# A change to a kernel

A Trainium2 kernel in Tile. Each change is traced through the code before it is run; then its result is given, and at the end why.

## The inputs

From the reference program:

~~~python
kernel_name = 'mk_gnn_preln_d4_gnn_r16_e114c2'
~~~

The reference program's inputs, by name, type and shape:

~~~text
x: float32 [6250, 128]
src: int32 [100000]
dst: int32 [100000]
edge_attr_128: float32 [100000, 128]
edge_attr_3: float32 [100000, 3]
edge_weight: float32 [100000]
L0_gnn_W_self: float32 [128, 128]
L0_gnn_W_neigh: float32 [128, 128]
L0_gnn_bias: float32 [128]
L1_gnn_W1: float32 [128, 128]
L1_gnn_b1: float32 [128]
L1_gnn_W2: float32 [128, 128]
L1_gnn_b2: float32 [128]
L1_gnn_W3: float32 [128, 128]
L1_gnn_b3: float32 [128]
L2_gnn_W_agg: float32 [3, 128, 128]
L2_gnn_W_root: float32 [3, 128, 128]
L2_gnn_b: float32 [3, 128]
L3_gnn_W1: float32 [128, 128]
L3_gnn_as1: float32 [128]
L3_gnn_ad1: float32 [128]
L3_gnn_We1: float32 [3, 128]
L3_gnn_ae1: float32 [128]
L3_gnn_b1: float32 [128]
L3_gnn_g1: float32 [128]
L3_gnn_be1: float32 [128]
L3_gnn_W2: float32 [128, 128]
L3_gnn_as2: float32 [128]
L3_gnn_ad2: float32 [128]
L3_gnn_We2: float32 [3, 128]
L3_gnn_ae2: float32 [128]
L3_gnn_b2: float32 [128]
L3_gnn_g2: float32 [128]
L3_gnn_be2: float32 [128]
L3_gnn_W3: float32 [128, 128]
L3_gnn_as3: float32 [128]
L3_gnn_ad3: float32 [128]
L3_gnn_We3: float32 [3, 128]
L3_gnn_ae3: float32 [128]
L3_gnn_b3: float32 [128]
L3_gnn_g3: float32 [128]
L3_gnn_be3: float32 [128]
~~~

## The kernel

This version passes the check below. Parts that the changes do not touch are left out, as marked.

~~~python
# ... lines 1 to 6 stand in the diff
from concourse._compat import with_exitstack
F32 = mybir.dt.float32
BF16 = mybir.dt.bfloat16
F8 = mybir.dt.float8e4
I32 = mybir.dt.int32
AF = mybir.ActivationFunctionType
OP = mybir.AluOpType
AX = mybir.AxisListType
PSUM = bass.MemoryType.PSUM
DRAM = bass.MemoryType.DRAM
N, D, E = 6250, 128, 100000
P = 125
C = E // P
T = N // P
PS = 112
HI, LO = 98, 64
SKIP = float(1 << 20)
NW, NG, WCAP = 5, 10, 128
# ... lines 25 to 27 left out
P1, C2 = 64, 400
N1, E1 = P1 * T, E - P * C2
R2, T2 = 122, 25
SELF = WCAP - NW
GP, WB = 5, 8
R_MAX = 5.0
@with_exitstack
def kernel_body(ctx: ExitStack, tc: tile.TileContext, a: dict, out: bass.AP):
    nc = tc.nc
    const = ctx.enter_context(tc.tile_pool(name="const", bufs=1))
    dram = ctx.enter_context(tc.tile_pool(name="dram", bufs=1, space=DRAM))
    work = ctx.enter_context(tc.tile_pool(name="work", bufs=2))
    def bulk(dst, src, eng=None):
        eng = eng or nc.sync
        eng.dma_start(dst[0:PS], src[0:PS])
        eng.dma_start(dst[PS:], src[PS:])
    def gather(dst, table, idx):
        nc.gpsimd.indirect_dma_start(
            out=dst, out_offset=None, in_=table,
            in_offset=bass.IndirectOffsetOnAxis(ap=idx, axis=0))
# ... lines 48 to 56 left out
    def tt(o, x, y, op):
        nc.vector.tensor_tensor(o, x, y, op)
# ... lines 59 to 65 left out
    def column(ap):
        return bass.AP(tensor=ap.tensor, offset=ap.offset, ap=[[1, 128], [1, 1]])
    def row(ap):
        return bass.AP(tensor=ap.tensor, offset=ap.offset, ap=[[128, 1], [1, 128]])
    def edges(ap, c0, n, width):
        return bass.AP(tensor=ap.tensor, offset=ap.offset + c0 * width,
                       ap=[[C * width, P], [1, n * width]])
    def nodes(ap, t0, n, width):
        return bass.AP(tensor=ap.tensor, offset=ap.offset + t0 * width,
                       ap=[[T * width, P], [1, n * width]])
# ... lines 76 to 88 left out
    given = edge_pool.enter_context(tc.tile_pool(name="given", bufs=1))
# ... lines 90 to 108 left out
    first = const.tile([P, 1], F32)
# ... lines 110 to 112 left out
    turn = {}
    def in_turn(instructions):
        for ins in instructions:
            ins = ins.ins
            if ins.engine in turn:
                tc.add_manual_dep(ins, turn[ins.engine], mybir.DependencyInfo(
                    mybir.DependencyClass.NoSync, mybir.DependencyReason.DATA), reason="in turn")
            turn[ins.engine] = ins.name
    def transpose(o, i):
        nc.tensor.transpose(o, i, ident[: i.shape[0], : i.shape[0]])
# ... lines 123 to 130 left out
        with tc.tile_pool(name="ord", bufs=1) as pool:
# ... lines 132 to 143 left out
        with tc.tile_pool(name="sort", bufs=1) as pool, tc.tile_pool(name="sort2", bufs=2) as pool2, \
# ... lines 145 to 169 left out
                at = pool.tile([P, HI], F32, name="at")
# ... lines 171 to 193 left out
    se_dram = dram.tile([SE, 2], I32)
# ... lines 195 to 208 left out
        with tc.tile_pool(name="st", bufs=1) as st, tc.tile_pool(name="st2", bufs=2) as st2, \
# ... lines 210 to 291 left out
        with tc.tile_pool(name="me", bufs=1) as pool, tc.tile_pool(name="me_ps", bufs=1, space=PSUM) as ps:
# ... lines 293 to 298 left out
        with tc.tile_pool(name="irr", bufs=1) as pool, tc.tile_pool(name="irr_ps", bufs=1, space=PSUM) as ps:
# ... lines 300 to 319 left out
        with tc.tile_pool(name="nd", bufs=1) as pool, tc.tile_pool(name="nd_ps", bufs=1, space=PSUM) as ps:
# ... lines 321 to 339 left out
    def layer_norm(h_sb, t0, n, at=None, as_power=False, x=None):
        at = t0 if at is None else at
# ... lines 342 to 362 left out
        for c0 in range(0, C, NB):
            rows = pool.tile([P, NB, D], F32, name="rows", bufs=3)
# ... lines 365 to 385 left out
            agg = pool.tile([P, 2, D], F32, name="agg", bufs=4)
# ... lines 387 to 414 left out
        turn = pool.tile([P, C], F32, name="turn")
# ... lines 416 to 426 left out
        nc.scalar.activation(cut, turn, AF.Sin, bias=quarter, scale=-2.0 * math.pi)
# ... lines 428 to 433 left out
        with tc.tile_pool(name="sf", bufs=1) as pool, tc.tile_pool(name="sf_ps", bufs=2, space=PSUM) as ps:
# ... lines 435 to 446 left out
        nc.scalar.dma_start(raw, bass.AP(tensor=ap.tensor, offset=ap.offset, ap=[[0, 3], [1, 128]]))
        part = [pool.tile([3, 128], BF16, name=f"{name}_part{k}") for k in range(3)]
        rows = pool.tile([3, 128], F32, name=name + "_rows")
# ... lines 450 to 478 left out
        for c0 in range(0, C, NB):
            rows = pool.tile([P, NB, D], F32, name="rows", bufs=3)
            ea = pool.tile([P, NB, D], F32, name="ea", bufs=3)
# ... lines 482 to 521 left out
    def filter_in_order(table, hist, src_all, wp, pool, ps, tails):
        NB, HB, DB = 8, 4, 16
        delta = R_MAX / (D - 1)
        fresh, neg_center, w1, w2, _, _ = filter_consts(wp)
# ... lines 526 to 533 left out
        if last_table:
            tc.add_manual_dep(start.ins, last_table[-1].ins.name, mybir.DependencyInfo(
# ... lines 536 to 554 left out
                rows = pool.tile([128, NB, D], F32, name="rows", bufs=4)
                ea = pool.tile([P, NB, D], F32, name="ea", bufs=4)
# ... lines 557 to 600 left out
        steps = C // HB
# ... lines 602 to 632 left out
            agg = pool.tile([128, 2, D], F32, name="agg", bufs=4)
# ... lines 634 to 687 left out
    def save_inv():
        with tc.tile_pool(name="si", bufs=1) as pool, tc.tile_pool(name="si_ps", bufs=1, space=PSUM) as ps:
# ... lines 690 to 694 left out
    def load_inv(g, pool):
        inv = pool.tile([128, NW, P], F32, name="inv")
# ... lines 697 to 703 left out
    def windows(pool, hi_t, id_t):
        with tc.tile_pool(name="wn", bufs=1) as wn, tc.tile_pool(name="wn_ps", bufs=2, space=PSUM) as ps:
            starts = s_raw.rearrange("p (g k) -> p g k", k=NW)
            at = wn.tile([P, NG], F32)
# ... lines 708 to 710 left out
            src = wn.tile([P, NG, WCAP], I32)
            blocks = bass.AP(tensor=a["src"].tensor, offset=a["src"].offset, ap=[[1, E], [1, 1]])
# ... lines 713 to 752 left out
    def build_adj(g, h, flat, pool, ps, hi_t, id_t, slots_b):
        q0, q1 = HALVES[h]
        n_q = q1 - q0
        adj = flat[:, :T * NW * n_q].rearrange("p (l k q) -> p k l q", l=T, k=NW)
# ... lines 757 to 770 left out
    def new_parts(pool, on_act=False):
        parts = pool.tile([128, T, 3, D], BF16, name="parts")
# ... lines 773 to 778 left out
    def split(parts, t0, n, h, pool, bufs=2):
# ... lines 780 to 782 left out
        nc.scalar.activation(parts[:P, t0:t0 + n, 1, :], r, AF.Copy)
        tt(parts[:P, t0:t0 + n, 2, :], r, parts[:P, t0:t0 + n, 1, :], OP.subtract)
    def norm_split(parts, h_t, pool, ps):
        for t0 in range(0, T, NW):
            h = pool.tile([P, NW, D], F32, name="h_norm")
            layer_norm(h, t0, NW, 0)
            split(parts, t0, NW, h, pool)
            turn_rows(h_t, t0, h, ps)
    def product_steps(parts, adj, g, h, agg, inv, ps):
        q0, q1 = HALVES[h]
        n = NW * (q1 - q0)
        o = ps.tile([128, NW * 64], F32, name="o", bufs=2)
        for l in range(T):
            for s in range(3):
                yield nc.tensor.matmul(o[:, :n], lhsT=parts[:, l, s, :], rhs=adj(l), start=(l == 0 and s == 0),
                                       stop=(l == T - 1 and s == 2))
        tt(agg[:, :, q0:q1], o[:, :n].rearrange("f (k q) -> f k q", k=NW), inv[:, :, q0:q1], OP.mult)
    def node_terms(h_t, agg, g, w_agg, w_self, bias, out_t, func, rows, ps):
        on_pe = []
        for k0, k1 in CHUNKS:
            y = ps.tile([128, 3, 128], F32, name="nt", bufs=2).rearrange("f k p -> f (k p)")[:, :(k1 - k0) * P]
            for n, (w, x) in enumerate(((w_self, h_t[:, NW * g + k0:NW * g + k1, :]), (w_agg, agg[:, k0:k1, :]))):
                on_pe.append(nc.tensor.matmul(y, lhsT=w, rhs=x.rearrange("f k p -> f (k p)"), start=n == 0, stop=n == 1))
            nc.scalar.activation(out_t[:, k0:k1, :].rearrange("f k p -> f (k p)"), y, func, bias=bias, scale=1.0)
        yield on_pe
        for k0, k1 in CHUNKS:
            r = ps.tile([128, 3, 128], F32, name="nt", bufs=2)[:P, :k1 - k0, :]
# ... lines 810 to 840 stand in the diff
        pieces = []
        for i in range(2):
# ... lines 843 to 850 stand in the diff
        for i in range(2):
            for h, (q0, q1) in enumerate(HALVES):
# ... lines 853 to 859 stand in the diff
        with tc.tile_pool(name="again", bufs=1) as tmp:
            load_edges(tmp, "dst_i")
            dst_f = tmp.tile([P, C], F32, name="dst_f")
            nc.vector.tensor_copy(dst_f, ed.dst_i)
            find_same(pool, dst_f)
    def regular():
# ... lines 866 to 870 left out
        bulk(x_sb.rearrange("p t f -> p (t f)"), nodes(a["x"], 0, T, D))
        with tc.tile_pool(name="r0", bufs=1) as wp:
# ... lines 873 to 876 left out
            with tc.tile_pool(name="r0w_ps", bufs=1, space=PSUM) as ps:
                w_s = weight_t(wp, ps, "w_s", a["L0_gnn_W_self"])
                w_n = weight_t(wp, ps, "w_n", a["L0_gnn_W_neigh"])
            bias = load(wp, "bias", column(a["L0_gnn_bias"]), [128, 1])
            with tc.tile_pool(name="r0i", bufs=1) as pool:
# ... lines 882 to 884 left out
            parts = new_parts(wp)
            h_t = wp.tile([128, T, P], F32, name="h_t")
            with tc.tile_pool(name="r0s", bufs=2) as pool, tc.tile_pool(name="r0s_ps", bufs=1, space=PSUM) as ps:
                norm_split(parts, h_t, pool, ps)
            with tc.tile_pool(name="r0a", bufs=2) as pool, tc.tile_pool(name="r0p", bufs=1, space=PSUM) as ps:
                def nodes_of(g, agg):
                    t0 = NW * g
                    y_t = pool.tile([128, NW, P], F32, name="y_t")
                    def rows(k0, k1, y):
                        x = x_sb[:, t0 + k0:t0 + k1, :]
                        stt(x, y, 0.0, x, OP.max, OP.add)
                    yield from node_terms(h_t, agg, g, w_n, w_s, bias, y_t, AF.Identity, rows, ps)
                    bulk(nodes(x_after[0], t0, NW, D), x_sb[:, t0:t0 + NW, :].rearrange("p t f -> p (t f)"))
                    h_n = pool.tile([P, NW, D], F32, name="h_n")
                    layer_norm(h_n, t0, NW, 0)
                    bulk(nodes(table[1], t0, NW, D), h_n.rearrange("p t f -> p (t f)"))
                before, follow, agg = iter(()), iter(()), None
                for g in range(NG):
                    for h in range(2):
                        n = NW * (HALVES[h][1] - HALVES[h][0])
                        flat = pool.tile([128, T * NW * 64], F8, name="adj", bufs=3)
# ... lines 906 to 910 left out
                        if h == 0:
                            if g:
                                follow = nodes_of(g - 1, agg)
                            agg = pool.tile([128, NW, P], F32, name="agg")
                            inv = load_inv(g, pool)
# ... lines 916 to 920 left out
        with tc.tile_pool(name="r1w", bufs=1) as wp:
# ... lines 922 to 929 left out
            with tc.tile_pool(name="r1e", bufs=2) as ep, tc.tile_pool(name="r1ep", bufs=1, space=PSUM) as ps:
                filter_in_order(table[1], hist, src_all, wp, ep, ps, tails)
            with tc.tile_pool(name="r1n", bufs=2) as np_, tc.tile_pool(name="r1p", bufs=1, space=PSUM) as ps:
                prod_fix(hist, np_, ps, tails)
        lt = Late(late.enter_context(tc.tile_pool(name="late", bufs=1)))
        h_t = lt.y_t
        with tc.tile_pool(name="r2x", bufs=2) as xp, tc.tile_pool(name="r2w", bufs=1) as wp, \
                tc.tile_pool(name="r2a", bufs=2) as pool, tc.tile_pool(name="r2p", bufs=1, space=PSUM) as ps:
            parts = [new_parts(xp, on_act=True)]
# ... lines 939 to 941 left out
            def nodes_of(i, g, agg):
                t0 = NW * g
                own = h_t[:, t0:t0 + NW, :]
                if i < 2:
                    yield from node_terms(h_t, agg, g, w_a[i], w_r[i], bias[i], own, AF.Relu, lambda k0, k1, y: split(
                        parts[i + 1], t0 + k0, k1 - k0, y, pool), ps)
                    return
                x = pool.tile([P, NW, D], F32, name="x_g")
                bulk(x.rearrange("p t f -> p (t f)"), nodes(x_after[1], t0, NW, D))
                yield from node_terms(h_t, agg, g, w_a[i], w_r[i], bias[i], own, AF.Identity, lambda k0, k1, y: tt(
                    x[:, k0:k1, :], y, x[:, k0:k1, :], OP.add), ps)
                bulk(nodes(x_dram, t0, NW, D), x.rearrange("p t f -> p (t f)"))
                h = pool.tile([P, NW, D], F32, name="h_g", bufs=1)
                layer_norm(h, 0, NW, 0, x=x)
                yield turn_rows(h_t, t0, h, ps)
            def units():
                for i in range(3):
                    if i < 2:
                        parts.append(new_parts(xp))
                    for g in range(NG):
                        inv = load_inv(g, pool)
                        agg = pool.tile([128, NW, P], F32, name="agg")
                        if i == g == 0:
                            first = [product_steps(parts[0], adj, 0, h, agg, inv, ps)
                                     for h, adj in enumerate(read_both(pool))]
                            with tc.tile_pool(name="r1tw", bufs=1) as nw, tc.tile_pool(name="r1t", bufs=2) as np_, \
                                    tc.tile_pool(name="r1tp", bufs=1, space=PSUM) as nps:
                                w3 = load(nw, "w3", a["L1_gnn_W3"], [128, 128])
                                b3 = row_parts(nw, "b3", a["L1_gnn_b3"])
                                for n, on_pe in enumerate(prod_columns(hist, node_row, w3, b3, parts[0], h_t, np_, nps, ps)):
                                    in_turn(on_pe)
                                    if n:
                                        for p in first:
# ... lines 975 to 990 stand in the diff
            for i in range(3):
                attention_split(i, lt)
        late.close()
    W = D + 2
# ... lines 995 to 997 left out
    gtable = [dram.tile([N, W], F32, name=f"gtable{i}") for i in range(3)]
    ghist = dram.tile([E, W], F32, name="ghist")
    x_dram = dram.tile([N, D], F32, name="x_dram")
    hot_dram = [dram.tile([128, 128 * 128], BF16, name=f"hot{g}") for g in range(GP)]
    hot_t_dram = [dram.tile([128, 128 * 128], BF16, name=f"hot_t{g}") for g in range(GP)]
    col_dram = [dram.tile([128, 128 * T], BF16, name=f"col{g}") for g in range(GP)]
    of_dram = [dram.tile([128, NW * WCAP], BF16, name=f"of{g}") for g in range(GP)]
    node_dram = [dram.tile([128, 64 * T * NW], BF16, name=f"node{g}") for g in range(GP)]
    ale_dram = [[dram.tile([128, WCAP], F32, name=f"ale{i}_{g}") for g in range(GP)] for i in range(3)]
    ade_dram = [dram.tile([P * C2, 1], F32, name=f"ade{i}") for i in range(3)]
    part_dram = [dram.tile([128, WCAP], BF16, name=f"part{g}") for g in range(GP)]
    late_hist = dram.tile([P * C2 + 1, W], F32, name="late_hist")
    run_dram = dram.tile([128, T2 * 128], BF16, name="run1")
    first_dram = dram.tile([128, T2 * C2], BF16, name="first1")
    KC = 5
    class Late:
        def __init__(self, pool):
            self.y_t = pool.tile([128, T, P], F32, name="y_t")
            self.src = pool.tile([128, C2], I32, name="l_src")
            self.same = pool.tile([P, C2], F32, name="l_same")
            self.pen = pool.tile([P, C2], F32, name="l_pen")
            self.first = pool.tile([P, 1], I32, name="l_first")
# ... lines 1020 to 1022 left out
            self.end = pool.tile([128, T2], I32, name="l_end")
            self.q = pool.tile([R2, T2], F32, name="l_q")
            self.c = pool.tile([R2, T2], F32, name="l_c")
            self.slot = pool.tile([128, C2], F32, name="l_slot")
            self.id_t = pool.tile([128, GP, 128], F32, name="l_id_t")
            self.vecs = [pool.tile([128, 6], F32, name=f"l_vecs{i}") for i in range(3)]
            self.w_ext = [pool.tile([128, W], F32, name=f"l_w_ext{i}") for i in range(3)]
            self.v = [pool.tile([128, 3], F32, name=f"l_v{i}") for i in range(3)]
            self.e_self = [pool.tile([128, 1], F32, name=f"l_e_self{i}") for i in range(3)]
    def late_run(ap, width):
        return bass.AP(tensor=ap.tensor, offset=ap.offset + E1 * width, ap=[[C2 * width, P], [1, C2 * width]])
    def late_nodes(ap, t0, n, width):
        return bass.AP(tensor=ap.tensor, offset=ap.offset + (N1 + t0) * width, ap=[[T2 * width, R2], [1, n * width]])
    def early_nodes(ap, h, width):
        return bass.AP(tensor=ap.tensor, offset=ap.offset + h * NW * GP * width, ap=[[T * width, P1], [1, NW * GP * width]])
    def floor_div(pool, q, r, x, by):
# ... lines 1039 to 1041 left out
        nc.vector.tensor_copy(q_i, q)
        nc.vector.tensor_copy(q, q_i)
        stt(r, q, -float(by), x, OP.mult, OP.add)
        ts(neg, r, 0.0, OP.is_lt)
# ... lines 1046 to 1078 stand in the diff
            nc.gpsimd.iota(slot_i, pattern=[[1, C2]], base=0, channel_multiplier=0)
            nc.vector.tensor_copy(lt.slot, slot_i)
            nc.vector.memset(lt.src[96:128], 0)
# ... lines 1082 to 1095 stand in the diff
            ts(s_f, nse[:, :, 0], -float(E1), OP.add)
            ts(e_f, nse[:, :, 1], -float(E1), OP.add)
            tt(has_l, e_f, s_f, OP.is_ge)
            floor_div(pool, lt.q, lt.c, s_f, C2)
            off = pool.tile([R2, T2], F32, name="le_off")
            ts(off, has_l, -SKIP, OP.mult, SKIP, OP.add)
            tt(lt.q, lt.q, off, OP.add)
            tt(e_f, e_f, has_l, OP.mult)
# ... lines 1104 to 1127 stand in the diff
            ts(first_l, first, float(C2) / C, OP.mult, float(E1), OP.add)
            inside = pool.tile([P, 2], F32, name="le_in")
            tt(inside[:, 0:1], fse[:, 0:1], first_l, OP.is_lt)
            ts(first_l, first_l, float(C2), OP.add)
            tt(inside[:, 1:2], fse[:, 1:2], first_l, OP.is_lt)
            tt(inside[:, 0:1], inside[:, 0:1], inside[:, 1:2], OP.mult)
# ... lines 1134 to 1153 stand in the diff
                return pool.tile([128, n], F32, name="ee_" + name)
# ... lines 1155 to 1160 stand in the diff
            nc.vector.tensor_copy(rel, nse[:, :, 0])
            ts(rel_end, nse[:, :, 1], 1.0, OP.add)
            nc.vector.tensor_copy(at, rel.rearrange("p (g k) -> p g k", k=NW)[:, :, 0])
            nc.vector.tensor_copy(at_i, at)
            ts(at3_i, at, 3.0, OP.mult)
# ... lines 1166 to 1171 stand in the diff
            own_of = pool.tile([128, NW, NW], BF16, name="ee_own_of")
            own_i = pool.tile([128, NW * NW], I32, name="ee_own_i")
            own_f = f32("own_f", NW * NW)
            nc.gpsimd.iota(own_i, pattern=[[1, NW], [-1, NW]], base=0, channel_multiplier=0)
            nc.vector.tensor_copy(own_f, own_i)
            ts(own_of.rearrange("p k j -> p (k j)"), own_f, 0.0, OP.is_equal)
# ... lines 1178 to 1183 left out
            ts(here[:, 2:3], here[:, 2:3], float(NW * GP), OP.mult)
            lo_i = pool.tile([128, GP * NW], I32, name="ee_lo_i")
            own_lo = f32("own_lo", GP * NW)
            nc.gpsimd.iota(lo_i, pattern=[[1, GP * NW]], base=0, channel_multiplier=0)
            nc.vector.tensor_copy(own_lo, lo_i)
# ... lines 1189 to 1199 stand in the diff
                    n = g * NW + k
                    ts(past, slot, rel[:, n:n + 1], OP.is_ge)
# ... lines 1202 to 1219 stand in the diff
                    ts(ale[:, SELF:], slot[:, 0:NW], 0.0, OP.mult, lt.e_self[i], OP.add)
# ... lines 1221 to 1259 stand in the diff
        with tc.tile_pool(name=f"sw{i}", bufs=1) as wp:
            bias, gamma, beta = (lt.vecs[i][:, k:k + 1] for k in range(3, 6))
            w_ext, e_self = lt.w_ext[i], lt.e_self[i]
            parts = wp.tile([128, 3, T], BF16, name="als_parts")
            late_d = wp.tile([R2, T2], F32, name="late_d")
            early_d = wp.tile([128, GP * NW], F32, name="early_d")
            ade = wp.tile([P, C2], F32, name="ade")
            bulk(ade, bass.AP(tensor=ade_dram[i].tensor, offset=ade_dram[i].offset, ap=[[C2, P], [1, C2]]))
            tails = wp.tile([P, W], F32, name="tails")
            with tc.tile_pool(name=f"sa{i}", bufs=2, side="right") as pool, \
                    tc.tile_pool(name=f"sap{i}", bufs=1, space=PSUM) as ps:
                ald = pool.tile([P, T], F32, name="ald", bufs=1)
                for t0 in range(0, T, 2):
                    y = ps.tile([P, 2, W], F32, name="y", bufs=4)
                    for j in range(2):
                        nc.tensor.matmul(y[:, j, :], lhsT=y_t[:, t0 + j, :], rhs=w_ext, start=True, stop=True)
                    nc.scalar.activation(hst[:, t0:t0 + 2, :D + 1], y[:, :, :D + 1], AF.Copy)
                    nc.vector.tensor_copy(ald[:, t0:t0 + 2], y[:, :, D + 1])
                    if (t0 + 2) % NCK == 0:
                        save_table(table, hst, t0 + 2 - NCK, NCK, W)
                bulk(nodes(own_d, 0, T, 1), ald)
                nc.sync.dma_start(late_d, late_nodes(own_d, 0, T2, 1))
                for h in range(2):
                    nc.sync.dma_start(early_d[h * P1:(h + 1) * P1], early_nodes(own_d, h, 1))
                nc.vector.memset(parts[96:128], 0.0)
# ... lines 1285 to 1292 left out
            with tc.tile_pool(name=f"sm{i}", bufs=2) as pool, tc.tile_pool(name=f"smp{i}", bufs=1, space=PSUM) as ps:
                split_edges(lt, i, table, own_d, bias, parts, early_d, late_d, ade, tails, stats, stats_l, pool, ps)
            with tc.tile_pool(name=f"sb{i}", bufs=2) as pool, tc.tile_pool(name=f"sbp{i}", bufs=2, space=PSUM) as ps:
# ... lines 1296 to 1299 left out
                w0, w1 = N1 / N, 1.0 - N1 / N
# ... lines 1301 to 1324 left out
    def split_edges(lt, i, table, own_d, bias, parts, early_d, late_d, ade, tails, stats, stats_l, pool, ps):
        hst, y_t = lt.hst, lt.y_t
        coef_t = {}
        def source_terms(g, al_s):
            for w0 in range(0, 128, WB):
                hot_t = pool.tile([128, WB, WCAP], BF16, name="hot_t")
                col = pool.tile([128, WB, T], BF16, name="col")
# ... lines 1332 to 1344 left out
        def softmax(g, al_s):
# ... lines 1346 to 1350 left out
            node = pool.tile([128, 2, NW], F32, name="node_w", bufs=1)
# ... lines 1352 to 1386 left out
        def ready(step):
            g, w0 = step // 32, step % 32 * 4
            if w0 % WB == 0:
                lt.hot = pool.tile([128, WB, 128], BF16, name="hot")
# ... lines 1391 to 1424 left out
                all_rows = pool.tile([128, NB, W], F32, name="rows", bufs=3)
# ... lines 1426 to 1464 left out
        def first_terms(al_s):
            XB, HW = 16, 64
            stores = []
            for h in range(2):
                m = pool.tile([128, T, NW, 32], F32, name="m").rearrange("p l k q -> p (l k q)").bitcast(BF16)
                hot_t, col = m[:, :HW * 128], m[:, HW * 128:HW * (128 + T)]
# ... lines 1471 to 1479 left out
            def columns(k):
                col = pool.tile([128, 4, T * NW], F32, name="hot_n", bufs=3)
                col = col.rearrange("p w n -> p (w n)").bitcast(BF16)[:, :KC * C2]
# ... lines 1483 to 1502 left out
            for b in range(8):
                _, hot_t, col = stores[b // 4]
                w0 = b % 4 * XB
# ... lines 1506 to 1527 left out
        traced = nc.cur_bb.bb.instructions
        n0 = len(traced)
        steps = GP * 32
# ... lines 1531 to 1541 left out
        for n, _ in enumerate(soft):
# ... lines 1543 to 1547 left out
        before, m = iter(()), None
        for step in range(steps):
# ... lines 1550 to 1560 left out
            if step + 2 < steps:
                hots.append(ready(step + 2))
            for _ in islice(before, 7):
                pass
            nc.scalar.activation(m[:P, :, :, u * 4:u * 4 + 4].rearrange("p l k q -> p k l q"),
                                 cnt[:P, :, :T * NW].rearrange("p w (k l) -> p k l w", k=NW), AF.Copy)
            if g < GP - 1:
                if s < 20:
                    for _ in islice(terms, 2 if s % 5 < 3 else 1):
                        pass
                else:
                    next(soft, None)
            while done < min(200, 10 + (step + 1) * 1.5):
                next(edges_late)
                done += 1
            if done >= 200:
                for _ in islice(edges_late, 2 if done < 206 else 1):
                    done += 1
            if u == 7:
                for _ in before:
                    pass
                before = product(unit, m)
        for _ in before:
# ... lines 1584 to 1596 stand in the diff
        gather_some(fixed, late_hist, lt.fix, P * C2)
        yield
        m_ps = ps.tile([P, P], F32, name="m_ps", tag="misc")
        transpose(m_ps, tails[:, AL:AL + 1].to_broadcast([P, P]))
# ... lines 1601 to 1616 left out
        carry = ps.tile([P, W], F32, name="carry", tag="misc")
# ... lines 1618 to 1629 left out
        all_agg = pool.tile([128, NK, W], F32, name="agg", tag="rows", bufs=3)
        agg = all_agg[:R2]
# ... lines 1632 to 1635 left out
        for _ in range(3):
# ... lines 1637 to 1674 left out
    def attention_layers(h_sb, arm=""):
        with tc.tile_pool(name=f"gat{arm}", bufs=1) as gp:
# ... lines 1677 to 1687 left out
            with tc.tile_pool(name=f"gat0{arm}", bufs=2) as pool, tc.tile_pool(name=f"gat0p{arm}", bufs=1, space=PSUM) as ps:
# ... lines 1689 to 1700 left out
    def attention(i, y_t, hst, ald, ade, tails, mean3, pen_t, slots, ald_dram, gtable, ghist, arm):
        def par(name):
            return a[f"L3_gnn_{name}{i + 1}"]
        with tc.tile_pool(name=f"gw{arm}{i}", bufs=1) as wp:
            vecs = wp.tile([128, 6], F32, name="vecs")
# ... lines 1706 to 1709 left out
            with tc.tile_pool(name=f"ga{arm}{i}", bufs=2) as pool, tc.tile_pool(name=f"gap{arm}{i}", bufs=1, space=PSUM) as ps:
                w_ext = wp.tile([128, W], F32, name="w_ext")
                nc.scalar.dma_start(w_ext[:, :D], par("W"))
                we = load(wp, "we", par("We"), [3, 128])
# ... lines 1714 to 1720 left out
                we_ps = ps.tile([128, 3], F32, name="we_ps")
# ... lines 1722 to 1756 left out
                    rows = pool.tile([P, NB, W], F32, name="rows", bufs=3)
# ... lines 1758 to 1811 left out
                    agg = pool.tile([P, NCK, W], F32, name="agg")
# ... lines 1813 to 1865 left out
        with tc.tile_pool(name="hg", bufs=1) as hp:
# ... lines 1867 to 1872 left out
        with tc.tile_pool(name="l0w", bufs=1) as wp:
# ... lines 1874 to 1887 left out
        with tc.tile_pool(name="l1w", bufs=1) as wp:
# ... lines 1889 to 1934 left out
        with tc.tile_pool(name="given_g", bufs=1) as pool:
# ... lines 1936 to 1964 left out
~~~

## The check

Each version is built for the chip and then run in the instruction-level simulator with its race detector on. The run must end, and the outputs must be finite and agree with the reference within bounds. A version can fail by a data race, a semaphore race, a deadlock, NaN or inf, wrong values, a read of memory that it has not written, or a refusal by the build. The simulator fills memory that was never written with NaN and refuses most reads of bytes that still belong to an earlier tile. Tile gives a tile its slot at its first write; tiles of one tag take their slots in the order in which the code first writes them, while other ready work may be reordered; a deadlock over slots is found when the kernel is built.

## Change 1, to the kernel above

~~~diff
--- before.py
+++ after.py
@@ -1,6 +1,6 @@
 import math
 from contextlib import ExitStack
-from itertools import islice
+from itertools import chain as chained, islice
 import concourse.bass as bass
 import concourse.tile as tile
 from concourse import mybir
@@ -810,31 +810,57 @@
             on_pe = [nc.tensor.transpose(r[:, k - k0, :], out_t[:, k, :], ident) for k in range(k0, k1)]
             rows(k0, k1, r)
             yield on_pe
-    def woven(units, after=(24, 46, 64, 120)):
-        follow = iter(())
-        for steps, then in units:
-            at = 0
-            for n in after:
-                in_turn(islice(steps, n - at))
-                at = n
-                in_turn(next(follow, ()))
-            in_turn(steps)
-            for piece in follow:
-                in_turn(piece)
+    def woven(units, beside):
+        def none():
+            return iter(())
+        follow, ahead = none(), next(units)
+        traced = nc.cur_bb.bb.instructions
+        n0 = len(traced)
+        while ahead:
+            steps, look, then = ahead
+            ahead = None
+            for at in range(15):
+                for _ in islice(steps, 10 if at < 14 else 11):
+                    pass
+                if at == 0:
+                    ahead = next(units, None)
+                if at in (2, 4, 6, 12):
+                    next(follow, None)
+                if at in (3, 5, 7, 9, 11):
+                    next(beside, None)
+                if 7 <= at < 11:
+                    next(look, None)
+            for _ in steps:
+                pass
+            for _ in follow:
+                pass
             follow = then()
-        for piece in follow:
-            in_turn(piece)
+        for _ in follow:
+            pass
+        for _ in beside:
+            pass
+        chain(traced[n0:])
+    def chain(instructions):
+        last = {}
+        for ins in instructions:
+            if ins.engine in (mybir.EngineType.PE, mybir.EngineType.DVE, mybir.EngineType.Activation):
+                if ins.engine in last:
+                    tc.add_manual_dep(ins, last[ins.engine], mybir.DependencyInfo(
+                        mybir.DependencyClass.NoSync, mybir.DependencyReason.DATA), reason="in turn")
+                last[ins.engine] = ins.name
     few = const.tile([128, 1], F32)
     nc.vector.memset(few, 1.0 - MANY)
     def check_counts(piece, at, pass_, pool):
         if at % 3 != pass_:
             return
+        yield
         n = piece.shape[1] // 4
         for i in range(4):
             over = pool.tile([128, 2000], BF16, name="over", bufs=1)
             sums = pool.tile([128, 1], F32, name="over_sum")
             nc.scalar.activation(over[:, :n], piece[:, i * n:(i + 1) * n], AF.Relu, bias=few, scale=1.0, accum_out=sums)
             tt(many, many, sums, OP.max)
+            yield
     def read_adj(g, h, pool, turn_):
         q0, q1 = HALVES[h]
         n, half_t = NW * (q1 - q0), T // 2
@@ -843,8 +869,10 @@
             piece = pool.tile([128, half_t * NW * 64], F8, name="piece", bufs=4)
             nc.sync.dma_start(piece[:, :half_t * n], adj_dram[g][h][:, i * half_t * n:(i + 1) * half_t * n])
             pieces.append(piece)
-            check_counts(piece[:, :half_t * n], 2 * (2 * g + h) + i, turn_, pool)
-        return lambda l: pieces[l // half_t][:, l % half_t * n:(l % half_t + 1) * n]
+        look = chained(*(check_counts(piece[:, :half_t * n], 2 * (2 * g + h) + i, turn_, pool)
+                         for i, piece in enumerate(pieces)))
+        next(look, None)
+        return look, lambda l: pieces[l // half_t][:, l % half_t * n:(l % half_t + 1) * n]
     def read_both(pool):
         half_t = T // 2
         pieces = {}
@@ -853,7 +881,8 @@
                 n = NW * (q1 - q0)
                 pieces[h, i] = piece = pool.tile([128, half_t * NW * 64], F8, name="piece", bufs=4)
                 nc.sync.dma_start(piece[:, :half_t * n], adj_dram[0][h][:, i * half_t * n:(i + 1) * half_t * n])
-                check_counts(piece[:, :half_t * n], 2 * h + i, 0, pool)
+                for _ in check_counts(piece[:, :half_t * n], 2 * h + i, 0, pool):
+                    pass
         return [lambda l, h=h, n=NW * (q1 - q0): pieces[h, l // half_t][:, l % half_t * n:(l % half_t + 1) * n]
                 for h, (q0, q1) in enumerate(HALVES)]
     def again(pool):
@@ -975,16 +1004,17 @@
                                             in_turn(islice(p, 3 * NW))
                                 for p in first:
                                     in_turn(p)
-                            yield iter(()), lambda: nodes_of(0, 0, agg)
+                            yield iter(()), iter(()), lambda: nodes_of(0, 0, agg)
                             continue
-                        yield product_steps(parts[i], read_adj(g, 0, pool, i), g, 0, agg, inv, ps), lambda: iter(())
-                        yield (product_steps(parts[i], read_adj(g, 1, pool, i), g, 1, agg, inv, ps),
-                               lambda i=i, g=g, agg=agg: nodes_of(i, g, agg))
-                    if i == 0:
-                        attention_weights(lt)
-                        late_edges(lt)
-                        early_edges(lt)
-            woven(units())
+                        for h in range(2):
+                            look, adj = read_adj(g, h, pool, i)
+                            yield (product_steps(parts[i], adj, g, h, agg, inv, ps), look,
+                                   (lambda i=i, g=g, agg=agg: nodes_of(i, g, agg)) if h else lambda: iter(()))
+            def beside():
+                yield from attention_weights(lt)
+                yield from late_edges(lt)
+                yield from early_edges(lt)
+            woven(units(), beside())
         with tc.tile_pool(name="l3", bufs=1) as gp:
             lt.hst = gp.tile([P, T, W], F32, name="hst")
             nc.vector.memset(lt.hst[:, :, ONE], 1.0)
@@ -1046,33 +1076,42 @@
         tt(q, q, neg, OP.subtract)
         stt(r, neg, float(by), r, OP.mult, OP.add)
     def attention_weights(lt):
-        with tc.tile_pool(name="aw", bufs=1) as pool, tc.tile_pool(name="aw_ps", bufs=1, space=PSUM) as ps:
+        with tc.tile_pool(name="aw", bufs=3) as pool, tc.tile_pool(name="aw_ps", bufs=1, space=PSUM) as ps:
+            wes = []
             for i in range(3):
                 def par(name):
                     return a[f"L3_gnn_{name}{i + 1}"]
-                vecs, w_ext, v = lt.vecs[i], lt.w_ext[i], lt.v[i]
                 for k, name in enumerate(("as", "ad", "ae", "b", "g", "be")):
-                    nc.scalar.dma_start(vecs[:, k:k + 1], column(par(name)))
-                nc.scalar.dma_start(w_ext[:, :D], par("W"))
+                    nc.scalar.dma_start(lt.vecs[i][:, k:k + 1], column(par(name)))
+                nc.scalar.dma_start(lt.w_ext[i][:, :D], par("W"))
                 we = pool.tile([3, 128], F32, name="aw_we")
                 nc.scalar.dma_start(we, par("We"))
+                wes.append(we)
+            yield
+            yield
+            for i in range(3):
+                vecs, w_ext, v = lt.vecs[i], lt.w_ext[i], lt.v[i]
                 w_ps = ps.tile([128, 128], F32, name="aw_ps", tag="once")
                 transpose(w_ps, w_ext[:, :D])
                 w_t = pool.tile([128, 128], F32, name="aw_w_t")
                 nc.vector.tensor_copy(w_t, w_ps)
+                yield
                 a_ps = ps.tile([128, 2], F32, name="aw_a_ps", tag="once")
                 nc.tensor.matmul(a_ps, lhsT=w_t, rhs=vecs[:, 0:2], start=True, stop=True)
                 nc.vector.tensor_copy(w_ext[:, D:W], a_ps)
+                yield
                 we_ps = ps.tile([128, 3], F32, name="aw_we_ps", tag="once")
-                transpose(we_ps, we)
+                transpose(we_ps, wes[i])
                 we_t = pool.tile([128, 3], F32, name="aw_we_t")
                 nc.vector.tensor_copy(we_t, we_ps)
+                yield
                 v_ps = ps.tile([128, 3], F32, name="aw_v_ps", tag="once")
                 nc.tensor.matmul(v_ps, lhsT=vecs[:, 2:3].to_broadcast([128, 128]), rhs=we_t, start=True, stop=True)
                 nc.vector.tensor_copy(v, v_ps)
                 mv = pool.tile([128, 3], F32, name="aw_mv")
                 tt(mv, mean_all, v, OP.mult)
                 nc.vector.tensor_reduce(lt.e_self[i], mv, AX.X, OP.add)
+                yield
     def late_edges(lt):
         with tc.tile_pool(name="le", bufs=1) as pool, tc.tile_pool(name="le_ps", bufs=1, space=PSUM) as ps:
             slot_i = pool.tile([128, C2], I32, name="le_slot")
@@ -1082,14 +1121,27 @@
             bulk(lt.src[:P], late_run(a["src"], 1))
             dst_i = pool.tile([P, C2], I32, name="le_dst")
             bulk(dst_i, late_run(a["dst"], 1))
+            nse = pool.tile([R2, T2, 2], I32, name="le_nse")
+            nc.sync.dma_start(nse.rearrange("p t k -> p (t k)"), late_nodes(se_dram, 0, T2, 2))
+            HC = C2 // 2
+            ea3s = []
+            for c0 in range(0, C2, HC):
+                ea3 = pool.tile([P, HC, 3], F32, name="le_ea3", bufs=2)
+                bulk(ea3.rearrange("p c k -> p (c k)"), bass.AP(
+                    tensor=a["edge_attr_3"].tensor, offset=a["edge_attr_3"].offset + (E1 + c0) * 3,
+                    ap=[[C2 * 3, P], [1, HC * 3]]))
+                ea3s.append(ea3)
+            yield
+            yield
             dst_f = pool.tile([P, C2], F32, name="le_dst_f")
             nc.vector.tensor_copy(dst_f, dst_i)
             nc.vector.tensor_copy(lt.first, dst_i[:, 0:1])
             nc.vector.memset(lt.same[:, 0:1], 0.0)
             tt(lt.same[:, 1:C2], dst_f[:, 1:C2], dst_f[:, 0:C2 - 1], OP.is_equal)
             ts(lt.pen, lt.same, BIG, OP.mult, -BIG, OP.add)
-            nse = pool.tile([R2, T2, 2], I32, name="le_nse")
-            nc.sync.dma_start(nse.rearrange("p t k -> p (t k)"), late_nodes(se_dram, 0, T2, 2))
+            fse_i = pool.tile([P, 2], I32, name="le_fse_i")
+            gather(fse_i, se_dram, lt.first)
+            yield
             s_f = pool.tile([R2, T2], F32, name="le_s")
             e_f = pool.tile([R2, T2], F32, name="le_e")
             has_l = pool.tile([R2, T2], F32, name="le_has")
@@ -1104,24 +1156,19 @@
             ts(off, has_l, -float(P * C2), OP.mult, float(P * C2), OP.add)
             nc.vector.memset(lt.end[96:128], P * C2)
             tt(lt.end[:R2], e_f, off, OP.add)
+            yield
             none = pool.tile([1, W], F32, name="le_none")
             nc.vector.memset(none, 0.0)
             nc.vector.memset(none[:, AL:AL + 1], -BIG)
             nc.sync.dma_start(late_hist[P * C2:], none)
-            HC = C2 // 2
-            for c0 in range(0, C2, HC):
-                ea3 = pool.tile([P, HC, 3], F32, name="le_ea3")
-                bulk(ea3.rearrange("p c k -> p (c k)"), bass.AP(
-                    tensor=a["edge_attr_3"].tensor, offset=a["edge_attr_3"].offset + (E1 + c0) * 3,
-                    ap=[[C2 * 3, P], [1, HC * 3]]))
+            for c0, ea3 in zip((0, HC), ea3s):
                 for i in range(3):
-                    ale = pool.tile([P, HC], F32, name="le_ale")
+                    ale = pool.tile([P, HC], F32, name="le_ale", bufs=2)
                     ts(ale, ea3[:, :, 0], lt.v[i][:P, 0:1], OP.mult)
                     for k in range(1, 3):
                         stt(ale, ea3[:, :, k], lt.v[i][:P, k:k + 1], ale, OP.mult, OP.add)
                     bulk(bass.AP(tensor=ade_dram[i].tensor, offset=ade_dram[i].offset + c0, ap=[[C2, P], [1, HC]]), ale)
-            fse_i = pool.tile([P, 2], I32, name="le_fse_i")
-            gather(fse_i, se_dram, lt.first)
+                    yield
             fse = pool.tile([P, 3], F32, name="le_fse")
             nc.vector.tensor_copy(fse[:, 0:2], fse_i)
             first_l = pool.tile([P, 1], F32, name="le_first")
@@ -1134,20 +1181,25 @@
             ts(inside[:, 1:2], inside[:, 0:1], -SKIP, OP.mult, SKIP, OP.add)
             ts(fse[:, 2:3], fse[:, 1:2], -float(E1), OP.add)
             stt(lt.fix, fse[:, 2:3], inside[:, 0:1], inside[:, 1:2], OP.mult, OP.add)
+            yield
             for c0 in range(0, T2, KC):
                 runs = pool.tile([128, KC, 128], BF16, name="le_runs")
                 cols = pool.tile([128, KC, C2], BF16, name="le_cols")
                 nc.vector.memset(runs[96:128], 0.0)
                 nc.vector.memset(cols[96:128], 0.0)
                 for c in range(KC):
+                    if c == 3:
+                        yield
                     ts(runs[:R2, c, :], lt.slot[:R2, :128], lt.q[:, c0 + c:c0 + c + 1], OP.is_equal)
                     ts(cols[:R2, c, :], lt.slot[:R2, :], lt.c[:, c0 + c:c0 + c + 1], OP.is_equal)
                 nc.sync.dma_start(run_dram[:, c0 * 128:(c0 + KC) * 128], runs.rearrange("p c j -> p (c j)"))
                 nc.sync.dma_start(first_dram[:, c0 * C2:(c0 + KC) * C2], cols.rearrange("p c j -> p (c j)"))
+                yield
             row_ps = ps.tile([128, P], F32, name="le_row")
             transpose(row_ps, dst_f[:, C2 - 1:C2].to_broadcast([P, 128]))
             stt(lt.flow_t, row_ps[:P, :], dst_f[:, 0:1], lower[:P, :P], OP.is_equal, OP.mult)
             ts(lt.pen_t, lt.flow_t, BIG, OP.mult, -BIG, OP.add)
+            yield
     def early_edges(lt):
         with tc.tile_pool(name="ee", bufs=1) as pool, tc.tile_pool(name="ee_ps", bufs=1, space=PSUM) as ps:
             def f32(name, n):
@@ -1155,6 +1207,8 @@
             nse = pool.tile([128, GP * NW, 2], I32, name="ee_nse")
             for h in range(2):
                 nc.sync.dma_start(nse[h * P1:(h + 1) * P1].rearrange("p t k -> p (t k)"), early_nodes(se_dram, h, 2))
+            yield
+            yield
             rel, rel_end, at = f32("rel", GP * NW), f32("rel_end", GP * NW), f32("at", GP)
             at_i = pool.tile([128, GP], I32, name="ee_at_i")
             at3_i = pool.tile([128, GP], I32, name="ee_at3_i")
@@ -1166,6 +1220,7 @@
             at_all = at[:, :, None].to_broadcast([128, GP, NW])
             for r in (rel, rel_end):
                 tt(r.rearrange("p (g k) -> p g k", k=NW), r.rearrange("p (g k) -> p g k", k=NW), at_all, OP.subtract)
+            yield
             slot = lt.slot[:, :WCAP]
             slot_b = pool.tile([128, T * NW], BF16, name="ee_slot_b")
             nc.vector.tensor_copy(slot_b, lt.slot[:, :T * NW])
@@ -1189,11 +1244,21 @@
             ts(own_lo, own_lo, here[:, 2:3], OP.add)
             blocks = bass.AP(tensor=a["src"].tensor, offset=a["src"].offset, ap=[[1, E], [1, 1]])
             blocks3 = bass.AP(tensor=a["edge_attr_3"].tensor, offset=a["edge_attr_3"].offset, ap=[[1, 3 * E], [1, 1]])
-            for g in range(GP):
-                src = pool.tile([128, WCAP], I32, name="ee_src")
-                ea = pool.tile([128, WCAP * 3], F32, name="ee_ea")
+            def loads(g):
+                src = pool.tile([128, WCAP], I32, name="ee_src", bufs=1)
+                ea = pool.tile([128, WCAP * 3], F32, name="ee_ea", bufs=1)
                 gather(src, blocks, at_i[:, g:g + 1])
                 gather(ea, blocks3, at3_i[:, g:g + 1])
+                return src, ea
+            def rows_of(g, w0):
+                rows = pool.tile([128, WB * WCAP], BF16, name="ee_rows", bufs=2)
+                nc.sync.dma_start(rows, bass.AP(tensor=part_dram[g].tensor, offset=part_dram[g].offset + w0 * WCAP,
+                                                ap=[[0, 128], [1, WB * WCAP]]))
+                return rows
+            given = loads(0)
+            yield
+            for g in range(GP):
+                src, ea = given
                 of = pool.tile([128, NW, WCAP], BF16, name="ee_of")
                 past, place, valid = f32("past", WCAP), f32("place", WCAP), f32("valid", WCAP)
                 for k in range(NW):
@@ -1202,18 +1267,21 @@
                     stt(of[:, k, :], slot, rel_end[:, n:n + 1], past, OP.is_lt, OP.mult)
                 nc.vector.tensor_copy(of[:, :, SELF:], own_of)
                 nc.sync.dma_start(of_dram[g], of.rearrange("p k j -> p (k j)"))
+                yield
                 nc.vector.tensor_copy(valid, of[:, 0, :])
                 nc.vector.memset(place, 0.0)
                 for k in range(1, NW):
                     tt(valid, valid, of[:, k, :], OP.add)
                     stt(place, of[:, k, :], float(k), place, OP.mult, OP.add)
+                yield
                 s_f, hi, lo = f32("s_f", WCAP), f32("hi", WCAP), f32("lo", WCAP)
                 nc.vector.tensor_copy(s_f, src)
                 floor_div(pool, hi, lo, s_f, T)
                 ts(hi[:, SELF:], slot[:, 0:NW], 0.0, OP.mult, here[:, 1:2], OP.add)
                 nc.vector.tensor_copy(lo[:, SELF:], own_lo[:, g * NW:(g + 1) * NW])
+                yield
                 for i in range(3):
-                    ale, v = f32("ale", WCAP), lt.v[i]
+                    ale, v = pool.tile([128, WCAP], F32, name="ee_ale", bufs=2), lt.v[i]
                     ts(ale, ea.rearrange("p (j k) -> p j k", k=3)[:, :, 0], v[:, 0:1], OP.mult)
                     for k in range(1, 3):
                         stt(ale, ea.rearrange("p (j k) -> p j k", k=3)[:, :, k], v[:, k:k + 1], ale, OP.mult, OP.add)
@@ -1221,39 +1289,46 @@
                     ts(past, valid, BIG, OP.mult, -BIG, OP.add)
                     tt(ale, ale, past, OP.add)
                     nc.sync.dma_start(ale_dram[i][g], ale)
+                    yield
                 ts(valid, valid, -256.0, OP.mult, 256.0, OP.add)
                 tt(hi, hi, valid, OP.add)
                 stt(place, place, float(T), lo, OP.mult, OP.add)
                 hi_b = pool.tile([128, WCAP], BF16, name="ee_hi_b")
                 nc.vector.tensor_copy(hi_b, hi)
                 nc.sync.dma_start(part_dram[g], hi_b)
+                if g + 1 < GP:
+                    given = loads(g + 1)
+                yield
                 hi_t = f32("hi_t", 128)
                 lo_t = pool.tile([128, 128], BF16, name="ee_lo_t")
                 for x, x_t in ((hi, hi_t), (lo, lo_t), (place, lt.id_t[:, g, :])):
                     t_ps = ps.tile([128, 128], F32, name="ee_t")
                     transpose(t_ps, x)
                     nc.vector.tensor_copy(x_t, t_ps)
+                    yield
+                rows = rows_of(g, 0)
                 for w0 in range(0, 128, WB):
-                    hot = pool.tile([128, WB, 128], BF16, name="ee_hot", bufs=1)
+                    hot = pool.tile([128, WB, 128], BF16, name="ee_hot", bufs=2)
                     for w in range(WB):
                         ts(hot[:, w, :], slot_b[:, :128], hi_t[:, w0 + w:w0 + w + 1], OP.is_equal)
                     nc.sync.dma_start(hot_dram[g][:, w0 * 128:(w0 + WB) * 128], hot.rearrange("p w h -> p (w h)"))
-                    node = pool.tile([128, WB // 2, T * NW], BF16, name="ee_node", bufs=1)
+                    col = pool.tile([128, WB, T], BF16, name="ee_col", bufs=2)
+                    tt(col, slot_b[:, None, :T].to_broadcast([128, WB, T]),
+                       lo_t[:, w0:w0 + WB, None].to_broadcast([128, WB, T]), OP.is_equal)
+                    nc.sync.dma_start(col_dram[g][:, w0 * T:(w0 + WB) * T], col.rearrange("p w l -> p (w l)"))
+                    yield
+                    node = pool.tile([128, WB // 2, T * NW], BF16, name="ee_node", bufs=2)
                     for w in range(0, WB, 2):
                         n = w0 + w + 1
                         ts(node[:, w // 2, :], slot_b, lt.id_t[:, g, n:n + 1], OP.is_equal)
                     nc.sync.dma_start(node_dram[g][:, w0 // 2 * T * NW:(w0 + WB) // 2 * T * NW],
                                       node.rearrange("p w n -> p (w n)"))
-                    rows = pool.tile([128, WB * WCAP], BF16, name="ee_rows", bufs=1)
-                    nc.sync.dma_start(rows, bass.AP(tensor=part_dram[g].tensor, offset=part_dram[g].offset + w0 * WCAP,
-                                                    ap=[[0, 128], [1, WB * WCAP]]))
-                    hot_t = pool.tile([128, WB * WCAP], BF16, name="ee_hot_t", bufs=1)
+                    hot_t = pool.tile([128, WB * WCAP], BF16, name="ee_hot_t", bufs=2)
                     ts(hot_t, rows, here[:, 0:1], OP.is_equal)
                     nc.sync.dma_start(hot_t_dram[g][:, w0 * 128:(w0 + WB) * 128], hot_t)
-                    col = pool.tile([128, WB, T], BF16, name="ee_col", bufs=1)
-                    tt(col, slot_b[:, None, :T].to_broadcast([128, WB, T]),
-                       lo_t[:, w0:w0 + WB, None].to_broadcast([128, WB, T]), OP.is_equal)
-                    nc.sync.dma_start(col_dram[g][:, w0 * T:(w0 + WB) * T], col.rearrange("p w l -> p (w l)"))
+                    if w0 + WB < 128:
+                        rows = rows_of(g, w0 + WB)
+                    yield
     def attention_split(i, lt):
         y_t, hst = lt.y_t, lt.hst
         table, own_d = gtable[i], ald_dram[i]
@@ -1584,13 +1659,7 @@
             pass
         for _ in edges_late:
             pass
-        chains = {}
-        for ins in traced[n0:]:
-            if ins.engine in (mybir.EngineType.PE, mybir.EngineType.DVE, mybir.EngineType.Activation):
-                if ins.engine in chains:
-                    tc.add_manual_dep(ins, chains[ins.engine], mybir.DependencyInfo(
-                        mybir.DependencyClass.NoSync, mybir.DependencyReason.DATA), reason="in turn")
-                chains[ins.engine] = ins.name
+        chain(traced[n0:])
     def late_fix(lt, tails, pool, ps):
         fixed = pool.tile([P, W], F32, name="fixed", bufs=1)
         nc.vector.memset(fixed, 0.0)
~~~

### Trace

1. Hunks in diff order.
- Import: `chain as chained`.
- `woven`: fetches one unit ahead at `at == 0`, advances `beside` and `look`, then calls `chain(traced[n0:])` for PE, DVE and Activation order.
- `check_counts`: becomes a generator; tags `over`, `over_sum`.
- `read_adj` returns `look` and the accessor; `piece` keeps bufs=4. `read_both` drains its checks.
- `units`: three-element yields; `beside()` replaces the inline weight and edge work.
- `attention_weights`: pool bufs 3, loads moved first, yields added; PSUM tag `once`.
- `late_edges`: `le_nse`, `le_ea3` (bufs 2) and the `fse_i` gather moved earlier; `le_ale` bufs 2.
- `early_edges`: `loads`, `rows_of`, double buffers on `ee_hot`, `ee_col`, `ee_node`, `ee_rows`, `ee_hot_t`, `ee_ale`.
- `split_edges`: its inline chaining loop becomes `chain`.

2. Matmul count in `woven`. `product_steps` yields T*3 = 150 matmuls. Fifteen trips of 10, the last of 11, pull all 150, and the eleventh request resumes the generator past its last yield, which runs `tt(agg[:, :, q0:q1], ...)`. So `agg` of a unit is written only at `at == 14`. `for _ in steps` then finds nothing.

3. `look`. For one unit the two piece numbers are 2(2g+h) and one more, so at most one is equal to `turn_` modulo 3. A matching `check_counts` yields once, then four times after its four quarters. `read_adj` consumes the first yield, and `at` 7 to 10 consume the four quarters. Nothing is dropped. The generator expression is expanded eagerly by `*`, so each `piece` is bound correctly.

4. `piece` slots. At `at == 0` of a unit, the current unit holds two pieces and the next takes two, which is four slots. The unit before has exhausted its steps and its look by then, so the slots being reused have no later reader. This closes without a cycle under `chain`.

5. Fetch-ahead and the generator's own variables. The line `ahead = next(units, None)` runs before `follow = then()` for the current unit. Does any `then` depend on variables that `units` rebinds when resumed? The general case binds defaults: `lambda i=i, g=g, agg=agg: nodes_of(i, g, agg)`, so it is safe. The first unit yields `lambda: nodes_of(0, 0, agg)` with no default. Here `agg` is a cell variable of `units`.

6. First trip by hand. Before the loop, `next(units)` runs i=0, g=0: `agg = pool.tile([128, NW, P], F32, name="agg")` (call it agg0), and the two `first` generators write agg0 halves 0 and 1. The tuple with the unbound lambda is yielded. In `woven`, at `at == 0`, `next(units, None)` resumes: `continue`, g=1, `inv = load_inv(1, pool)`, `agg = pool.tile(...)` (agg1), then `read_adj(1, 0, ...)` and the yield for (g=1, h=0). The cell now holds agg1.
At the end of this empty unit, `follow = then()` evaluates `nodes_of(0, 0, agg)` with agg1. In the earlier `woven`, `then()` was called before the `for` advanced `units`, so the same lambda still saw agg0.

7. Consequence. In the unit (1, 0), at `at == 2` after 30 matmuls, `next(follow, None)` enters `nodes_of(0, 0, agg1)` and `node_terms`. There `x` is `agg[:, k0:k1, :]` and `nc.tensor.matmul(y, lhsT=w, rhs=x...)` is traced. The first write of agg1 is the `tt` at `at == 14` of this same unit, by step 2, and only for half 0; half 1 comes one unit later. Could something else write agg1 earlier? `product_steps` is the only printed writer, and no printed line after `agg = pool.tile(...)` fills it. So the matmul reads a tile with no write before it in the trace. The second chunk is read in the same resumption of the generator, also unwritten.
agg0, holding the right sums for group 0, is never read. Tile cannot repair this: the dependency it records is the later `tt` waiting for the read, not the read waiting for the write, and `chain` keeps PE in that traced order too.

8. How it shows. The slot of agg1 is given at its first write, which has not happened at the read. Whatever bytes are addressed, they are unwritten or those of an earlier tile, which the simulator fills with NaN or refuses to read. A build that insists on a slot could instead report waiting, since the write waits for the reader; that depends on the builder and is not printed.

9. `agg` and `inv` slots elsewhere. agg of g+1 is first written at the end of (g+1, 0), and agg of g-1 has its last read in `follow` during (g, 0). Two slots suffice. `inv` of g+1 loads at `at == 0` of (g, 1), after `inv` of g-1 has had its last read. Both close.

10. `parts` across layers. For (i=1, g=0, h=0), group 9 of layer 0 is still being split into `parts[1]` by `follow`. Its rows l = 45 to 49 are read from matmul 135 on, and the splits come at `at` 4 and 6, after at most 70 matmuls. The write is traced before the read, so it closes on `at in (2, 4, 6, 12)`.

11. `attention_weights`. Three `aw_we` tiles are written before any is transposed; bufs=3 holds all. Each `once` PSUM tile is copied out before the next one is written. `lt.v` and `lt.e_self` are complete before `late_edges` and `early_edges` start, by `yield from` order.

12. `late_edges`. `lt.first` is copied from `dst_i` before `gather(fse_i, se_dram, lt.first)`. Two `le_ea3` tiles live at once against bufs=2. `le_ale` alternates over two slots and each has its store traced first. Closed.

13. `early_edges`. `loads(g + 1)` with bufs=1 comes after the last reads of `ee_src` (`s_f` copy) and `ee_ea` (three `ale` passes). `part_dram[g]` is stored before `rows_of(g, 0)` reads it. `rows_of` keeps at most two live. Each doubled tag adds about 2 KB per partition or less; the SBUF total cannot be formed from the printed lines.

14. Weighing. One fault stands: the late-bound `agg` of the first unit, taken on every schedule because it is fixed when the Python is traced. Its first effect is a TensorE read of agg1 before any write. A build-time complaint about slots is the possible alternative. The forecast is a failure by a read of memory not written.

Verdict before the run: it reads memory that it has not written, or goes out of bounds (chance of passing: 4 in 100).

### Result

The version read memory that it had not written, or went out of bounds.

~~~text
RuntimeError: Attempt to read data for sbuf tensor agg_22837 (id: 3422) accessed memory that's potentially conflicting with
  - hot_p_10474 (line 759, id: 1073)
  - hot_p_10500 (line 759, id: 1075)
  - hot_p_10526 (line 759, id: 1077)
  - hot_p_10552 (line 759, 
~~~

## Trying a fix

Steps 5 to 7 found this fault. The refused read of agg_22837 is the rhs read of agg1 in node_terms, and the hot_p tiles are the earlier owners of its bytes; the list is cut. The repair tried here binds agg0 when the first unit yields.

~~~diff
--- before.py
+++ after.py
@@ -1005,5 +1005,5 @@
                                 for p in first:
                                     in_turn(p)
-                            yield iter(()), iter(()), lambda: nodes_of(0, 0, agg)
+                            yield iter(()), iter(()), lambda agg=agg: nodes_of(0, 0, agg)
                             continue
                         for h in range(2):
~~~

The default is evaluated before `units` is resumed, so group 0 reads the agg that both halves of `first` wrote; the other lambda already binds its names. No tile, slot or instruction is added. With two agg slots, group 0's last read precedes the first write of group 2. The remaining risk is a fault that the early stop hid, such as one in the reordered `beside` work or the later attention layers. The printed order there closes, so a pass is likely. Chance of passing: 82 in 100.

The patched version passed the check.

The pass confirms that binding `agg` in the first unit's lambda closes the refused read, and that nothing it hid fails the check; the patched version was not run on a chip. It cures the fault, adds no order and gives up nothing of the change: the fetch-ahead stays. An equal place would be `woven`, with `then()` called before `next(units, None)` and its result kept in a name of its own until the old `follow` is drained. The other lambda that uses `agg` already binds it.

## Why change 1 failed

Python looks up a closure variable when the lambda is called, not when it is made; the rule comes from the language and the code. The lambda also stands unbound in the passing kernel, where `for steps, then in units` called `then()` before it advanced `units`. On a chip the fault would harm too: by the code, group 0's terms would come from bytes that do not hold its sums (not run).

The trace in hindsight. The forecast was right, and steps 5 to 7 decided it; they hold. Step 8 left open NaN, a refused read or a build complaint; the message settles it as a refused read of bytes that may belong to earlier tiles. The trips that step 10 gives for the splits rest on `CHUNKS`, which is left out. Step 13 could form no space total; the build reached the simulator, and the patched version passed, which also clears the doubled buffers and moved loads for the check.

To carry over. When a loop begins to fetch the next item of a generator before it calls the current item's callback, check each lambda the generator yields for variables it rebinds on resuming, the special first case included.
